# A change to a kernel

A Trainium2 kernel in Tile for eight cores. Each change is traced through the code before it is run; then its result is given, and at the end why.

## The inputs

From the reference program:

~~~python
kernel_name = 'mk_adj_ffn_d2_adj_r2_130863'
~~~

The reference program's inputs, by name, type and shape, before any split over the cores:

~~~text
x: bfloat16 [128, 128, 128]
adj: bfloat16 [128, 128, 128]
L0_gnn_W_w: bfloat16 [128, 128]
L0_gnn_W_b: bfloat16 [128]
L0_gnn_a_w: bfloat16 [256]
L0_gnn_a_b: bfloat16 [1]
L0_ffn_ln_w: bfloat16 [128]
L0_ffn_ln_b: bfloat16 [128]
L0_ffn_W: bfloat16 [128, 128]
L0_ffn_b: bfloat16 [128]
L1_gnn_weight: bfloat16 [256, 128]
L1_gnn_bias: bfloat16 [128]
L1_ffn_Wr: bfloat16 [128, 8]
L1_ffn_br: bfloat16 [8]
L1_ffn_ln_g: bfloat16 [8, 128]
L1_ffn_ln_b: bfloat16 [8, 128]
L1_ffn_W1: bfloat16 [8, 128, 512]
L1_ffn_b1: bfloat16 [8, 512]
L1_ffn_W2: bfloat16 [8, 512, 128]
L1_ffn_b2: bfloat16 [8, 128]
~~~

## The kernel

This version passes the check below. Lines that stand in the diff are not repeated here, as marked.

~~~python
from concourse import mybir
from concourse.masks import make_identity
F32 = mybir.dt.float32
F16 = mybir.dt.float16
BF = mybir.dt.bfloat16
A = mybir.AluOpType
F = mybir.ActivationFunctionType
ET = mybir.EngineType
X_AX = mybir.AxisListType.X
NG = 16
# ... lines 11 to 24 stand in the diff
        "x": (("core_a", "core_b", "hbm"), None, None),
        "adj": (("core_a", "core_b", "hbm"), None, None),
    }
def kernel(tc, ins, outs):
    nc = tc.nc
    out = outs[0]
    with (
        tc.sbuf_pool(name="const", bufs=1) as cp,
        tc.sbuf_pool(name="big", bufs=1) as bp,
# ... lines 34 to 43 stand in the diff
            t = cp.tile(shape, BF, name="l_" + name)
            eng.dma_start(out=t[:], in_=ap)
            return t
        for g in range(NGRP):
            gs = slice(g * GPG, (g + 1) * GPG)
            nc.sync.dma_start(out=xb[:, gs, :], in_=ins["x"][gs, :, :].rearrange("g n d -> n g d"))
            nc.sync.dma_start(out=ab[:, gs, :], in_=ins["adj"][gs, :, :].rearrange("g n d -> n g d"))
        q = nc.scalar
        ww = load(q, "ww", [128, 128], ins["L0_gnn_W_w"][:, :])
        a2 = load(q, "a2", [128, 1], ins["L0_gnn_a_w"][128:256].rearrange("(p o) -> p o", o=1))
        wb = load(q, "wb", [128, 1], ins["L0_gnn_W_b"][:].rearrange("(p o) -> p o", o=1))
        fw = load(q, "fw", [128, 128], ins["L0_ffn_W"][:, :])
        flw = load(q, "flw", [128, 128], ins["L0_ffn_ln_w"][:].partition_broadcast(128))
# ... lines 57 to 74 stand in the diff
        idb = cp.tile([128, 128], BF, name="idb")
        nc.vector.tensor_copy(idb[:], id32[:])
        idh = cp.tile([128, 128], F16, name="idh")
# ... lines 78 to 94 stand in the diff
        def centre_free(src, name):
            m = cp.tile([128, 1], F32, name=name + "m")
            nc.vector.tensor_reduce(m[:], src, X_AX, A.add)
            nc.vector.tensor_scalar(m[:], m[:], -1.0 / 128, None, A.mult)
            o = cp.tile([128, 128], F32, name=name)
            nc.vector.tensor_scalar(o[:], src, m[:, 0:1], None, A.add)
            return o
        wc = centre_free(ww[:], "wc")
        a2f = cp.tile([128, 1], F32, name="a2f")
        nc.vector.tensor_copy(a2f[:], a2[:])
        nc.tensor.matmul(Y[0][:, 0:128], wc[:], id32[:], start=True, stop=True)
        nc.tensor.matmul(Y[0][:, 128:129], wc[:], a2f[:], start=True, stop=True)
        gat_w = cp.tile([128, 129], F16, name="gat_w")
# ... lines 108 to 239 stand in the diff
        def f_mm(g, it):
            nc.tensor.matmul(Y[g][:, :], cmh[:] if it == 0 else ffn_w[:], sn_of[g][:], start=(it == 0), stop=True)
        def f_tanh(g, it):
            st = st_of[g] = {}
            st["t"] = wp.tile([128, T], F16, name="t")
            nc.scalar.activation(st["t"][:], Y[g][:, :], F.Tanh)
        def f_acc(g, it):
            nc.tensor.matmul(Y[g][:, :], id001[:], st_of[g]["t"][:], start=False, stop=True, skip_group_check=True)
        def f_silu(g, it):
            s = st_of[g]["s"] = wp.tile([128, T], F16, name="s")
# ... lines 250 to 258 stand in the diff
        def f_sq(g, it):
            s = st_of[g]["s"]
            q = st_of[g]["sq"] = wp.tile([128, T], BF, name="sq")
# ... lines 262 to 424 stand in the diff
~~~

## The check

Each version is built for the chip and then run in the instruction-level simulator with its race detector on. The run must end, and the outputs must be finite and agree with the reference within bounds. A version can fail by a data race, a semaphore race, a deadlock, NaN or inf, wrong values, a read of memory that it has not written, or a refusal by the build. The simulator fills memory that was never written with NaN and refuses most reads of bytes that still belong to an earlier tile. Tile gives a tile its slot at its first write; tiles of one tag take their slots in the order in which the code first writes them, while other ready work may be reordered; a deadlock over slots is found when the kernel is built.

## Change 1, to the kernel above

~~~diff
--- before.py
+++ after.py
@@ -11,14 +11,15 @@
 GPG = 4
 NGRP = NG // GPG
 T = GPG * 128
+PC = 2 * GPG
 N_IT = 30
 EPS = 1e-5
 PERIOD = 5820
 SCHED = (
+    {"mm": 763, "tanh": 1227, "acc": 1854, "silu": 2346, "s1": 3316, "sq": 2973, "msq": 3995, "s2": 3458, "v": 4198, "pow": 4400, "tr": 5563, "sn": 6035, "bias": 4407},
     {"mm": 2424, "tanh": 2887, "acc": 3600, "silu": 4064, "s1": 4691, "sq": 4691, "msq": 5239, "s2": 5155, "v": 5494, "pow": 5696, "tr": 6850, "sn": 7513, "bias": 5297},
+    {"mm": 3050, "tanh": 3513, "acc": 4140, "silu": 4604, "s1": 5830, "sq": 5571, "msq": 6169, "s2": 6240, "v": 6579, "pow": 6781, "tr": 7940, "sn": 8404, "bias": 8510},
     {"mm": 4848, "tanh": 5346, "acc": 5973, "silu": 6437, "s1": 7116, "sq": 7064, "msq": 7529, "s2": 7528, "v": 7895, "pow": 8097, "tr": 9687, "sn": 10151, "bias": 7258},
-    {"mm": 763, "tanh": 1227, "acc": 1854, "silu": 2346, "s1": 3316, "sq": 2973, "msq": 3995, "s2": 3458, "v": 4198, "pow": 4400, "tr": 5563, "sn": 6035, "bias": 4407},
-    {"mm": 3050, "tanh": 3513, "acc": 4140, "silu": 4604, "s1": 5830, "sq": 5571, "msq": 6169, "s2": 6240, "v": 6579, "pow": 6781, "tr": 7940, "sn": 8404, "bias": 8510},
 )
 def input_shard_spec():
     return {
@@ -34,10 +35,12 @@
         tc.sbuf_pool(name="work", bufs=6) as wp,
         tc.sbuf_pool(name="small", bufs=8) as sp,
         tc.psum_pool(name="pr", bufs=2) as pr,
-        tc.psum_pool(name="pq", bufs=1) as pq,
     ):
         py_cm = tc.psum_pool(name="py", bufs=1)
         py = py_cm.__enter__()
+        pq_cm = tc.psum_pool(name="pq", bufs=1)
+        pq = pq_cm.__enter__()
+        everything = {ET.PE, ET.Activation, ET.DVE, ET.Pool}
         xb = bp.tile([128, NG, 128], BF, name="xb")
         ab = bp.tile([128, NG, 128], BF, name="ab")
         def load(eng, name, shape, ap):
@@ -57,18 +60,20 @@
         flb = load(q, "flb", [128, 128], ins["L0_ffn_ln_b"][:].partition_broadcast(128))
         fb = load(q, "fb", [128, 1], ins["L0_ffn_b"][:].rearrange("(p o) -> p o", o=1))
         q = nc.sync
-        gw = load(q, "gw", [128, 2, 128], ins["L1_gnn_weight"][:, :].rearrange("(k d) f -> d k f", k=2))
-        gb_ = load(q, "gb", [128, 1], ins["L1_gnn_bias"][:].rearrange("(p o) -> p o", o=1))
-        wr = load(q, "wr", [128, 8], ins["L1_ffn_Wr"][:, :])
-        br_bc = load(q, "br", [128, 8], ins["L1_ffn_br"][:].partition_broadcast(128))
         lng = load(q, "lng", [128, 8], ins["L1_ffn_ln_g"][:, :].rearrange("e d -> d e"))
         lnb = load(q, "lnb", [128, 8], ins["L1_ffn_ln_b"][:, :].rearrange("e d -> d e"))
         w1 = load(q, "w1", [128, 8, 512], ins["L1_ffn_W1"][:, :, :].rearrange("e d h -> d e h"))
         b1r = load(q, "b1r", [1, 8 * 512], ins["L1_ffn_b1"][:, :].flatten().rearrange("(o p) -> o p", o=1))
+        gw = load(q, "gw", [128, 2, 128], ins["L1_gnn_weight"][:, :].rearrange("(k d) f -> d k f", k=2))
+        wr = load(q, "wr", [128, 8], ins["L1_ffn_Wr"][:, :])
+        br_bc = load(q, "br", [128, 8], ins["L1_ffn_br"][:].partition_broadcast(128))
         w2 = load(q, "w2", [128, 8, 4, 128], ins["L1_ffn_W2"][:, :, :].rearrange("e (c h) d -> h e c d", c=4))
-        b2sel = cp.tile([32, 4, 128], BF, name="b2sel")
+        gbrow = cp.tile([128, 128], BF, name="gbrow")
+        nc.gpsimd.memset(gbrow[:], 0.0)
+        q.dma_start(out=gbrow[0:1, :], in_=ins["L1_gnn_bias"][:].rearrange("(o p) -> o p", o=1))
+        b2sel = cp.tile([PC * 8, PC, 128], BF, name="b2sel")
         nc.gpsimd.memset(b2sel[:], 0.0)
-        for c in range(4):
+        for c in range(PC):
             q.dma_start(out=b2sel[8 * c:8 * c + 8, c, :], in_=ins["L1_ffn_b2"][:, :])
         id32 = cp.tile([128, 128], F32, name="id32")
         make_identity(nc, id32[:])
@@ -78,17 +83,15 @@
         nc.vector.tensor_copy(idh[:], id32[:])
         id001 = cp.tile([128, 128], F16, name="id001")
         nc.vector.tensor_scalar(id001[:], id32[:], 0.01, None, A.mult)
-        cm32 = cp.tile([128, 128], F32, name="cm32")
-        nc.vector.tensor_scalar(cm32[:], id32[:], -1.0 / 128, None, A.add)
         cmh = cp.tile([128, 128], F16, name="cmh")
-        nc.vector.tensor_copy(cmh[:], cm32[:])
+        nc.vector.tensor_scalar(cmh[:], id32[:], -1.0 / 128, None, A.add)
         def const(name, shape, dt, val):
             t = cp.tile(shape, dt, name=name)
             nc.gpsimd.memset(t[:], val)
             return t
         meanh = const("meanh", [128, 1], F16, 1.0 / 128)
         meanb = const("meanb", [128, 1], BF, 1.0 / 128)
-        mhalf = const("mhalf", [128, 2 * GPG], F32, -0.5)
+        mhalf = const("mhalf", [128, PC], F32, -0.5)
         onesh = const("onesh", [128, T], F16, 1.0)
         onesb = const("onesb", [1, 128], BF, 1.0 / 128)
         Y = [py.tile([128, T], F32, name="Y%d" % g) for g in range(NGRP)]
@@ -108,132 +111,176 @@
         nc.vector.tensor_copy(gat_w[:], Y[0][:, 0:129])
         wbf = cp.tile([128, 1], F32, name="wbf")
         nc.vector.tensor_copy(wbf[:], wb[:])
-        gbf = cp.tile([128, 1], F32, name="gbf")
-        fbias = cp.tile([128, 1], F32, name="fbias")
         ffn_w = cp.tile([128, 128], F16, name="ffn_w")
         fbrow = cp.tile([128, 128], F16, name="fbrow")
         nc.gpsimd.memset(fbrow[:], 0.0)
+        wl = cp.tile([128, 128], F32, name="wl")
+        nc.gpsimd.tensor_tensor(wl[:], fw[:], flw[:], A.mult)
+        wlb = cp.tile([128, 128], F32, name="wlb")
+        nc.gpsimd.tensor_tensor(wlb[:], fw[:], flb[:], A.mult)
         def prep_ffn():
-            wl = cp.tile([128, 128], F32, name="wl")
-            nc.gpsimd.tensor_tensor(wl[:], fw[:], flw[:], A.mult)
             wlc = centre_free(wl[:], "wlc")
-            wlb = cp.tile([128, 128], F32, name="wlb")
-            nc.gpsimd.tensor_tensor(wlb[:], fw[:], flb[:], A.mult)
+            fbias = cp.tile([128, 1], F32, name="fbias")
             nc.vector.tensor_reduce(fbias[:], wlb[:], X_AX, A.add)
             nc.vector.tensor_tensor(fbias[:], fbias[:], fb[:], A.add)
-            nc.tensor.matmul(Y[1][:, 0:128], wlc[:], id32[:], start=True, stop=True)
-            nc.vector.tensor_copy(ffn_w[:], Y[1][:, 0:128])
-            nc.tensor.matmul(Y[1][0:1, 128:256], fbias[:], id32[:], start=True, stop=True)
-            nc.vector.tensor_copy(fbrow[0:1, :], Y[1][0:1, 128:256])
+            p = pr.tile([128, T], F32, name="PR")
+            nc.tensor.matmul(p[:, 0:128], wlc[:], id32[:], start=True, stop=True)
+            nc.tensor.matmul(p[0:1, 128:256], fbias[:], id32[:], start=True, stop=True)
+            nc.scalar.copy(ffn_w[:], p[:, 0:128])
+            nc.scalar.copy(fbrow[0:1, :], p[0:1, 128:256])
         gnn_w = cp.tile([128, 256], F16, name="gnn_w")
         wrh = cp.tile([128, 8], F16, name="wrh")
         def prep_gnn():
-            nc.gpsimd.tensor_copy(gbf[:], gb_[:])
             p = pr.tile([128, T], F32, name="PR")
             nc.tensor.matmul(p[:, 0:256], cmh[:], gw[:].rearrange("p k f -> p (k f)"), start=True, stop=True)
             nc.tensor.matmul(p[:, 256:264], cmh[:], wr[:], start=True, stop=True)
-            nc.vector.tensor_copy(gnn_w[:], p[:, 0:256])
-            nc.vector.tensor_copy(wrh[:], p[:, 256:264])
+            nc.scalar.copy(gnn_w[:], p[:, 0:256])
+            nc.scalar.copy(wrh[:], p[:, 256:264])
         w1h = cp.tile([128, 8, 512], F16, name="w1h")
         lsub = cp.tile([128, 8], F32, name="lsub")
         lngf = cp.tile([128, 8], F32, name="lngf")
+        me = cp.tile([128, 8, 128], F16, name="me")
+        def prep_me():
+            nc.gpsimd.tensor_copy(lngf[:], lng[:])
+            nc.gpsimd.tensor_tensor(lsub[:], lnb[:], lng[:], A.subtract)
+            nc.gpsimd.tensor_scalar(lsub[:], lsub[:], 1.0 / 128, None, A.mult)
+            for e in range(8):
+                nc.gpsimd.tensor_scalar(me[:, e, :], id32[:], lngf[:, e:e + 1], lsub[:, e:e + 1], A.mult, A.add)
         def prep_expert(e):
-            if e == 0:
-                nc.gpsimd.tensor_copy(lngf[:], lng[:])
-                nc.gpsimd.tensor_tensor(lsub[:], lnb[:], lng[:], A.subtract)
-                nc.gpsimd.tensor_scalar(lsub[:], lsub[:], 1.0 / 128, None, A.mult)
-            m = wp.tile([128, 128], F16, name="me")
-            nc.gpsimd.tensor_scalar(m[:], id32[:], lngf[:, e:e + 1], lsub[:, e:e + 1], A.mult, A.add)
             p = pr.tile([128, T], F32, name="PR")
-            nc.tensor.matmul(p[:], m[:], w1[:, e, :], start=True, stop=False)
+            nc.tensor.matmul(p[:], me[:, e, :], w1[:, e, :], start=True, stop=False)
             nc.tensor.matmul(p[:], onesb[:], b1r[:, e * 512:(e + 1) * 512], start=False, stop=True)
-            nc.vector.tensor_copy(w1h[:, e, :], p[:])
-        def rsqrt(v, dtype, n=GPG):
+            evac(e, w1h[:, e, :], p[:])
+        def evac(which, dst, src):
+            if which % 2 == 0:
+                nc.scalar.copy(dst, src)
+            else:
+                nc.vector.tensor_copy(dst, src)
+        def pow_half(v, dtype, n=GPG):
             r = sp.tile([128, n], dtype, name="rs%d" % n + str(dtype))
             nc.gpsimd.tensor_tensor(r[:], v, mhalf[:, 0:n], A.pow)
             return r
-        def stats1(sT):
-            sq = wp.tile([128, T], BF, name="sq")
-            nc.vector.tensor_tensor(sq[:], sT, sT, A.mult)
-            q = pq.tile([128, 64], F32, name="Q1")
-            for c in range(GPG):
-                nc.tensor.matmul(q[:, c:c + 1], sT[:, c * 128:(c + 1) * 128], meanh[:], start=True, stop=True)
-            msq = sp.tile([128, GPG], F32, name="msq")
-            nc.scalar.activation(msq[:], q[:, 0:GPG], F.Square)
-            return sq, msq
-        def stats2(sq):
-            q = pq.tile([128, 64], F32, name="Q2")
-            for c in range(GPG):
-                nc.tensor.matmul(q[:, 8 + c:9 + c], sq[:, c * 128:(c + 1) * 128], meanb[:], start=True, stop=True)
-            return q[:, 8:8 + GPG]
-        def var_eps(m2, msq):
-            v = sp.tile([128, GPG], F32, name="v")
-            nc.vector.scalar_tensor_tensor(v[:], m2, EPS, msq[:], op0=A.add, op1=A.subtract)
-            return v
-        def var0(sT):
-            sq, msq = stats1(sT)
-            m2 = stats2(sq)
-            d = sp.tile([128, GPG], F32, name="d0")
-            nc.vector.tensor_tensor(d[:], m2, msq[:], A.subtract)
-            return d
-        def variance(sT):
-            d = var0(sT)
-            v = sp.tile([128, GPG], F32, name="v")
-            nc.vector.tensor_scalar(v[:], d[:], 0.0, EPS, A.max, A.add)
-            return v
+        def chunk(ap, c):
+            return ap[:, c * 128:(c + 1) * 128]
+        def comb(ap, j):
+            return ap.rearrange("p (i j) -> p j i", j=GPG)[:, j, :]
         def bcast(r16):
             rb = pr.tile([128, T], F16, name="PR")
             for c in range(GPG):
-                nc.tensor.transpose(rb[:, c * 128:(c + 1) * 128], r16[:, c:c + 1].to_broadcast([128, 128]), idh[:])
+                nc.tensor.transpose(chunk(rb[:], c), r16[:, c:c + 1].to_broadcast([128, 128]), idh[:])
             return rb
         def scale(sT, rb):
             sn = wp.tile([128, T], F16, name="sn")
             nc.vector.tensor_tensor(sn[:], sT, rb[:], A.mult)
             return sn
-        XT = [bp.tile([128, T], F16, name="XT%d" % g) for g in range(NGRP)]
+        def per_chunk(ap, w):
+            return ap.rearrange("p (c o) -> p c o", o=1).to_broadcast([128, ap.shape[1], w])
+        def pair_var(st, srcs, pick=chunk, extra=None, extra2=None):
+            def a():
+                st["sq"] = []
+                for sT in srcs():
+                    sq = wp.tile([128, T], BF, name="sq")
+                    nc.vector.tensor_tensor(sq[:], sT, sT, A.mult)
+                    st["sq"].append(sq)
+                q = st["q1"] = pq.tile([128, 128], F32, name="Q1")
+                for i, sT in enumerate(srcs()):
+                    for c in range(GPG):
+                        k = i * GPG + c
+                        nc.tensor.matmul(q[:, k:k + 1], pick(sT, c), meanh[:], start=True, stop=True)
+                        if extra is not None:
+                            extra(q, k, pick(sT, c))
+            def b():
+                m = st["msq"] = sp.tile([128, PC], F32, name="pmsq")
+                nc.scalar.activation(m[:], st["q1"][:, 0:PC], F.Square)
+                if extra2 is not None:
+                    extra2()
+                q = st["q2"] = pq.tile([128, 128], F32, name="Q2")
+                for i, sq in enumerate(st["sq"]):
+                    for c in range(GPG):
+                        k = i * GPG + c
+                        nc.tensor.matmul(q[:, k:k + 1], pick(sq[:], c), meanb[:], start=True, stop=True)
+            def c():
+                d = st["d"] = sp.tile([128, PC], F32, name="d0")
+                nc.vector.tensor_tensor(d[:], st["q2"][:, 0:PC], st["msq"][:], A.subtract)
+            return [a, b, c]
+        def clamp_pow(st, key, eps, dtype):
+            v = sp.tile([128, PC], F32, name="v" + key)
+            nc.vector.tensor_scalar(v[:], st["d"][:], 0.0, eps, A.max, A.add)
+            st[key] = pow_half(v[:], dtype, PC)
+        def weave(*tracks):
+            items = [(lag + i, n, f) for n, (lag, fs) in enumerate(tracks) for i, f in enumerate(fs)]
+            for _, _, f in sorted(items, key=lambda z: z[:2]):
+                f()
+        XT = bp.tile([128, NG * 128], F16, name="XT")
+        xT = bp.tile([128, NG * 128], F16, name="xT")
         adjT = bp.tile([128, NG, 128], BF, name="adjT")
-        def gat(g):
-            gs = slice(g * GPG, (g + 1) * GPG)
-            ps = pr.tile([128, T], BF, name="PR")
-            for c in range(GPG):
-                nc.tensor.transpose(ps[:, c * 128:(c + 1) * 128], xb[:, g * GPG + c, :], idb[:])
-            xT = wp.tile([128, T], F16, name="xT")
-            nc.vector.tensor_copy(xT[:], ps[:])
-            ps = pr.tile([128, T], BF, name="PR")
-            for c in range(GPG):
-                nc.tensor.transpose(ps[:, c * 128:(c + 1) * 128], ab[:, g * GPG + c, :], idb[:])
-            nc.scalar.copy(adjT[:, gs, :].rearrange("p g i -> p (g i)"), ps[:])
-            v = variance(xT[:])
-            r = rsqrt(v[:], F32)
-            h = Y[g][:, :].rearrange("p (c d) -> p c d", c=GPG)
-            q = pq.tile([128, 64], F32, name="Q1")
-            for c in range(GPG):
-                nc.tensor.matmul(h[:, c, :], xT[:, c * 128:(c + 1) * 128], gat_w[:, 0:128], start=True, stop=True)
-                nc.tensor.matmul(q[:, c:c + 1], xT[:, c * 128:(c + 1) * 128], gat_w[:, 128:129], start=True, stop=True)
-            f = sp.tile([128, GPG], F32, name="f")
-            nc.vector.tensor_tensor(f[:], q[:, 0:GPG], r[:], A.mult)
-            Eb = sp.tile([128, GPG], BF, name="Eb")
-            nc.scalar.activation(Eb[:], f[:], F.Exp)
-            rE = sp.tile([128, GPG], F32, name="rE")
-            nc.vector.tensor_tensor(rE[:], Eb[:], r[:], A.mult)
-            hE = wp.tile([128, GPG, 128], BF, name="hE")
-            nc.vector.tensor_tensor(hE[:], h, rE[:].rearrange("p (c o) -> p c o", o=1).to_broadcast([128, GPG, 128]), A.mult)
-            n = Y[g][:, :]
-            den = pr.tile([128, T], F32, name="PR")
-            for c in range(GPG):
-                cs = slice(c * 128, (c + 1) * 128)
-                nc.tensor.matmul(den[:, cs], Eb[:, c:c + 1].to_broadcast([128, 128]), adjT[:, g * GPG + c, :], start=True, stop=True)
-                nc.tensor.matmul(n[:, cs], hE[:, c, :], adjT[:, g * GPG + c, :], start=True, stop=True)
-            rd = wp.tile([128, T], F32, name="rd")
-            nc.vector.reciprocal(rd[:], den[:])
-            nd = wp.tile([128, T], F32, name="nd")
-            nc.vector.tensor_tensor(nd[:], n, rd[:], A.mult)
-            nc.vector.scalar_tensor_tensor(XT[g][:], nd[:], wbf[:, 0:1], xT[:], op0=A.add, op1=A.add)
         sn_of = {}
-        def normT(g):
-            v = variance(XT[g][:])
-            r = rsqrt(v[:], F16)
-            sn_of[g] = scale(XT[g][:], bcast(r[:]))
+        def gsl(ap, g):
+            return ap[:, g * T:(g + 1) * T]
+        def gat(p):
+            st = {}
+            grp = (2 * p, 2 * p + 1)
+            def tr_x():
+                for g in grp:
+                    ps = pr.tile([128, T], BF, name="PR")
+                    for c in range(GPG):
+                        nc.tensor.transpose(chunk(ps[:], c), xb[:, g * GPG + c, :], idb[:])
+                    nc.scalar.copy(gsl(xT, g), ps[:])
+            def tr_adj():
+                for g in grp:
+                    ps = pr.tile([128, T], BF, name="PR")
+                    for c in range(GPG):
+                        nc.tensor.transpose(chunk(ps[:], c), ab[:, g * GPG + c, :], idb[:])
+                    nc.vector.tensor_copy(adjT[:, g * GPG:(g + 1) * GPG, :].rearrange("p g i -> p (g i)"), ps[:])
+            def logit(q, k, xc):
+                nc.tensor.matmul(q[:, 16 + k:17 + k], xc, gat_w[:, 128:129], start=True, stop=True)
+            def hmm():
+                clamp_pow(st, "r", EPS, F32)
+                for g in grp:
+                    for c in range(GPG):
+                        nc.tensor.matmul(chunk(Y[g], c), chunk(gsl(xT, g), c), gat_w[:, 0:128], start=True, stop=True)
+            def soft():
+                f = sp.tile([128, PC], F32, name="f")
+                nc.vector.tensor_tensor(f[:], st["q1"][:, 16:16 + PC], st["r"][:], A.mult)
+                st["E"] = sp.tile([128, PC], BF, name="Eb")
+                nc.scalar.activation(st["E"][:], f[:], F.Exp)
+                rE = sp.tile([128, PC], F32, name="rE")
+                nc.vector.tensor_tensor(rE[:], st["E"][:], st["r"][:], A.mult)
+                st["hE"] = []
+                for i, g in enumerate(grp):
+                    hE = wp.tile([128, GPG, 128], BF, name="hE")
+                    nc.vector.tensor_tensor(hE[:], Y[g][:, :].rearrange("p (c d) -> p c d", c=GPG), per_chunk(rE[:, i * GPG:(i + 1) * GPG], 128), A.mult)
+                    st["hE"].append(hE)
+            def agg():
+                q = pq.tile([128, 128], F32, name="Q2")
+                for k in range(PC):
+                    nc.tensor.matmul(q[:, k:k + 1], adjT[:, p * PC + k, :], st["E"][:, k:k + 1], start=True, stop=True)
+                rd = sp.tile([128, PC], F32, name="rd")
+                nc.vector.reciprocal(rd[:], q[:, 0:PC])
+                st["o"] = []
+                for i, g in enumerate(grp):
+                    for c in range(GPG):
+                        nc.tensor.matmul(chunk(Y[g], c), adjT[:, g * GPG + c, :], st["hE"][i][:, c, :], start=True, stop=True)
+                    o = wp.tile([128, GPG, 128], F16, name="go")
+                    nc.vector.tensor_tensor(o[:], Y[g][:, :].rearrange("p (c d) -> p c d", c=GPG), per_chunk(rd[:, i * GPG:(i + 1) * GPG], 128), A.mult)
+                    st["o"].append(o)
+            def back():
+                for i, g in enumerate(grp):
+                    ps = pr.tile([128, T], F32, name="PR")
+                    for c in range(GPG):
+                        nc.tensor.matmul(chunk(ps[:], c), xb[:, g * GPG + c, :], idb[:], start=True, stop=False)
+                        nc.tensor.matmul(chunk(ps[:], c), st["o"][i][:, c, :], idh[:], start=False, stop=True)
+                    nc.scalar.activation(gsl(XT, g), ps[:], F.Identity, bias=wbf[:, 0:1])
+            return [tr_x, tr_adj] + pair_var(st, lambda: [gsl(xT, g) for g in grp], extra=logit) + [hmm, soft, agg, back]
+        def norm(p):
+            st = {}
+            grp = (2 * p, 2 * p + 1)
+            def pw():
+                clamp_pow(st, "rh", EPS, F16)
+            def ap():
+                for i, g in enumerate(grp):
+                    sn_of[g] = scale(gsl(XT, g), bcast(st["rh"][:, i * GPG:(i + 1) * GPG]))
+            return pair_var(st, lambda: [gsl(XT, g) for g in grp]) + [pw, ap]
         st_of = {}
         def f_bias(g, it):
             nc.tensor.matmul(Y[g][:, :], fbrow[:], onesh[:], start=True, stop=False)
@@ -250,9 +297,9 @@
             nc.scalar.activation(s[:], Y[g][:, :], F.Silu)
         def f_s1(g, it):
             s = st_of[g]["s"]
-            q = st_of[g]["q1"] = pq.tile([128, 64], F32, name="Q1")
+            q = st_of[g]["q1"] = pq.tile([128, 128], F32, name="Q1")
             for c in range(GPG):
-                nc.tensor.matmul(q[:, c:c + 1], s[:, c * 128:(c + 1) * 128], meanh[:], start=True, stop=True)
+                nc.tensor.matmul(q[:, c:c + 1], chunk(s, c), meanh[:], start=True, stop=True)
         def f_msq(g, it):
             m = st_of[g]["msq"] = sp.tile([128, GPG], F32, name="msq")
             nc.scalar.activation(m[:], st_of[g]["q1"][:, 0:GPG], F.Square)
@@ -262,163 +309,207 @@
             nc.vector.tensor_tensor(q[:], s[:], s[:], A.mult)
         def f_s2(g, it):
             sq = st_of[g]["sq"]
-            q = st_of[g]["q2"] = pq.tile([128, 64], F32, name="Q2")
+            q = st_of[g]["q2"] = pq.tile([128, 128], F32, name="Q2")
             for c in range(GPG):
-                nc.tensor.matmul(q[:, c:c + 1], sq[:, c * 128:(c + 1) * 128], meanb[:], start=True, stop=True)
+                nc.tensor.matmul(q[:, c:c + 1], chunk(sq, c), meanb[:], start=True, stop=True)
         def f_v(g, it):
             st = st_of[g]
             v = st["v"] = sp.tile([128, GPG], F32, name="v")
             nc.vector.scalar_tensor_tensor(v[:], st["q2"][:, 0:GPG], EPS, st["msq"][:], op0=A.add, op1=A.subtract)
         def f_pow(g, it):
-            st_of[g]["r"] = rsqrt(st_of[g]["v"][:], F16)
+            st_of[g]["r"] = pow_half(st_of[g]["v"][:], F16)
         def f_tr(g, it):
             st_of[g]["rb"] = bcast(st_of[g]["r"])
         def f_sn(g, it):
             sn_of[g] = scale(st_of[g]["s"][:], st_of[g]["rb"])
         STAGE = {"bias": f_bias, "mm": f_mm, "tanh": f_tanh, "acc": f_acc, "silu": f_silu, "s1": f_s1, "msq": f_msq,
                  "sq": f_sq, "s2": f_s2, "v": f_v, "pow": f_pow, "tr": f_tr, "sn": f_sn}
-        def ffn_end(g):
-            y = Y[g][:, :]
-            nc.tensor.matmul(y, ffn_w[:], sn_of[g][:], start=True, stop=True)
-            nc.vector.scalar_tensor_tensor(XT[g][:], y, fbias[:, 0:1], XT[g][:], op0=A.add, op1=A.add)
-        def gnn(g):
-            sn = sn_of[g]
-            p2 = Y[g][:, :]
-            for c in range(GPG):
-                cs = slice(c * 128, (c + 1) * 128)
-                nc.tensor.matmul(p2[:, cs], sn[:, cs], gnn_w[:, 128:256], start=True, stop=True)
-            p2s = wp.tile([128, T], BF, name="p2s")
-            nc.scalar.copy(p2s[:], p2)
-            o = pr.tile([128, T], F32, name="PR")
-            nc.tensor.matmul(o[:], gnn_w[:, 0:128], sn[:], start=True, stop=False)
-            for c in range(GPG):
-                cs = slice(c * 128, (c + 1) * 128)
-                nc.tensor.matmul(o[:, cs], p2s[:, cs], adjT[:, g * GPG + c, :], start=False, stop=(c == GPG - 1))
-            ro = wp.tile([128, T], F16, name="ro")
-            nc.scalar.activation(ro[:], o[:], F.Relu, bias=gbf[:, 0:1])
-            nc.vector.tensor_tensor(XT[g][:], XT[g][:], ro[:], A.add)
+        def ffn_end(p):
+            grp = (2 * p, 2 * p + 1)
+            def mm():
+                for g in grp:
+                    nc.tensor.matmul(Y[g][:, :], fbrow[:], onesh[:], start=True, stop=False)
+                    nc.tensor.matmul(Y[g][:, :], idh[:], gsl(XT, g), start=False, stop=False)
+                    nc.tensor.matmul(Y[g][:, :], ffn_w[:], sn_of[g][:], start=False, stop=True)
+            def ev():
+                for g in grp:
+                    evac(g, gsl(XT, g), Y[g][:, :])
+            return [mm, ev]
+        def gnn(p):
+            st = {}
+            grp = (2 * p, 2 * p + 1)
+            def p2():
+                st["p2"] = []
+                for g in grp:
+                    for c in range(GPG):
+                        nc.tensor.matmul(chunk(Y[g], c), chunk(sn_of[g], c), gnn_w[:, 128:256], start=True, stop=True)
+                    t = wp.tile([128, T], BF, name="p2s")
+                    evac(g, t[:], Y[g][:, :])
+                    st["p2"].append(t)
+            def o1():
+                st["o"] = []
+                for g in grp:
+                    o = pr.tile([128, T], F32, name="PR")
+                    nc.tensor.matmul(o[:], gbrow[:], onesh[:], start=True, stop=False)
+                    nc.tensor.matmul(o[:], gnn_w[:, 0:128], sn_of[g][:], start=False, stop=False)
+                    st["o"].append(o)
+            def o2():
+                for i, g in enumerate(grp):
+                    for c in range(GPG):
+                        nc.tensor.matmul(chunk(st["o"][i], c), chunk(st["p2"][i], c), adjT[:, g * GPG + c, :], start=False, stop=(c == GPG - 1))
+            def res():
+                for i, g in enumerate(grp):
+                    o = st["o"][i]
+                    if i == 0:
+                        ro = wp.tile([128, T], F16, name="ro")
+                        nc.scalar.activation(ro[:], o[:], F.Relu)
+                        st["ro"] = ro
+                    else:
+                        nc.vector.scalar_tensor_tensor(gsl(XT, g), o[:], 0.0, gsl(XT, g), op0=A.max, op1=A.add)
+                nc.vector.tensor_tensor(gsl(XT, grp[0]), gsl(XT, grp[0]), st["ro"][:], A.add)
+            return [p2, o1, o2, res]
         xc_of = {}
         gate_of = {}
+        gT_of = {}
         X = bp.tile([128, NG, 128], F32, name="X")
-        def route(g):
-            gs = slice(g * GPG, (g + 1) * GPG)
-            xT = XT[g]
-            q = pq.tile([128, 64], F32, name="Q1")
-            for c in range(GPG):
-                nc.tensor.matmul(q[:, 16 + c * 8:24 + c * 8], xT[:, c * 128:(c + 1) * 128], wrh[:], start=True, stop=True)
-            qs = sp.tile([128, GPG, 8], F32, name="qs")
-            nc.scalar.copy(qs[:], q[:, 16:16 + GPG * 8].rearrange("p (c e) -> p c e", e=8))
-            d = var0(xT[:])
-            vv = sp.tile([128, 2, GPG], F32, name="vv")
-            nc.vector.tensor_scalar(vv[:, 0, :], d[:], 0.0, EPS, A.max, A.add)
-            dm = sp.tile([128, GPG], F32, name="dm")
-            nc.vector.tensor_scalar(dm[:], d[:], 0.0, 1.0 + EPS, A.max, A.mult)
-            nc.vector.tensor_scalar(vv[:, 1, :], dm[:], EPS * EPS, None, A.add)
-            r = rsqrt(vv[:].rearrange("p a b -> p (a b)"), F32, 2 * GPG)
-            rh = sp.tile([128, GPG], F16, name="rh")
-            nc.vector.tensor_copy(rh[:], r[:, GPG:2 * GPG])
-            sn = scale(xT[:], bcast(rh[:]))
-            pc = Y[g][:, :]
-            nc.tensor.matmul(pc, cmh[:], sn[:], start=True, stop=True)
-            xc = bp.tile([128, T], F16, name="xc%d" % g)
-            nc.scalar.activation(xc[:], pc, F.Copy, bias=1.0)
-            xc_of[g] = xc
-            l = sp.tile([128, GPG, 8], F32, name="l")
-            bc = lambda ap: ap.rearrange("p (c o) -> p c o", o=1).to_broadcast([128, GPG, 8])
-            nc.gpsimd.tensor_tensor(l[:], qs[:], bc(r[:, 0:GPG]), A.mult)
-            brx = br_bc[:].rearrange("p (o e) -> p o e", o=1).to_broadcast([128, GPG, 8])
-            nc.gpsimd.tensor_tensor(l[:], l[:], brx, A.add)
-            m1 = sp.tile([128, GPG], F32, name="m1")
-            nc.vector.tensor_reduce(m1[:], l[:], X_AX, A.max)
-            e1 = sp.tile([128, GPG, 8], F32, name="e1")
-            nc.vector.tensor_tensor(e1[:], l[:], bc(m1[:]), A.is_ge)
-            l2 = sp.tile([128, GPG, 8], F32, name="l2")
-            nc.vector.scalar_tensor_tensor(l2[:], e1[:], -1e30, l[:], op0=A.mult, op1=A.add)
-            m2 = sp.tile([128, GPG], F32, name="m2")
-            nc.vector.tensor_reduce(m2[:], l2[:], X_AX, A.max)
-            e2 = sp.tile([128, GPG, 8], F32, name="e2")
-            nc.vector.tensor_tensor(e2[:], l2[:], bc(m2[:]), A.is_ge)
-            dd = sp.tile([128, GPG], F32, name="dd")
-            nc.gpsimd.tensor_tensor(dd[:], m2[:], m1[:], A.subtract)
-            th = sp.tile([128, GPG], F32, name="th")
-            nc.scalar.activation(th[:], dd[:], F.Tanh, scale=0.5)
-            wa = sp.tile([128, GPG], F32, name="wa")
-            nc.gpsimd.tensor_scalar(wa[:], th[:], -0.5, 0.5, A.mult, A.add)
-            wb_ = sp.tile([128, GPG], F32, name="wb")
-            nc.gpsimd.tensor_scalar(wb_[:], th[:], 0.5, 0.5, A.mult, A.add)
-            nc.gpsimd.tensor_tensor(e1[:], e1[:], bc(wa[:]), A.mult)
-            nc.gpsimd.tensor_tensor(e2[:], e2[:], bc(wb_[:]), A.mult)
-            gate = bp.tile([128, GPG, 8], F32, name="gate%d" % g)
-            nc.gpsimd.tensor_tensor(gate[:], e1[:], e2[:], A.add)
-            gate_of[g] = gate
-            gb = sp.tile([128, 32], BF, name="gb")
-            nc.gpsimd.tensor_copy(gb[:], gate[:].rearrange("p c e -> p (c e)"))
-            pt = pq.tile([32, 128], BF, name="Q2")
-            nc.tensor.transpose(pt[:], gb[:], idb[:])
-            gT = sp.tile([32, 128], BF, name="gT")
-            nc.vector.tensor_copy(gT[:], pt[:])
+        def route(p):
+            st = {}
+            grp = (2 * p, 2 * p + 1)
+            bc = lambda ap: per_chunk(ap, 8)
+            def logit(q, k, xc):
+                nc.tensor.matmul(q[:, 16 + 8 * k:24 + 8 * k], xc, wrh[:], start=True, stop=True)
+            def pw():
+                clamp_pow(st, "r12", EPS * EPS / (1.0 + EPS), F16)
+                clamp_pow(st, "r1", EPS, F32)
+            def copy_q():
+                qs = st["qs"] = sp.tile([128, PC, 8], F32, name="qs")
+                nc.scalar.copy(qs[:], st["q1"][:, 16:16 + PC * 8].rearrange("p (c e) -> p c e", e=8))
+            def ap():
+                for i, g in enumerate(grp):
+                    rb = bcast(st["r12"][:, i * GPG:(i + 1) * GPG])
+                    sn = wp.tile([128, T], F16, name="sn")
+                    nc.vector.tensor_tensor(sn[:].rearrange("p (j i) -> p j i", j=GPG), gsl(XT, g).rearrange("p (i j) -> p j i", j=GPG),
+                                            rb[:].rearrange("p (j i) -> p j i", j=GPG), A.mult)
+                    nc.tensor.matmul(Y[g][:, :], cmh[:], sn[:], start=True, stop=True)
+            def xcs():
+                for i, g in enumerate(grp):
+                    xc = xc_of[g] = bp.tile([128, T], F16, name="xc%d" % g)
+                    if i == 0:
+                        nc.scalar.activation(xc[:], Y[g][:, :], F.Copy, bias=1.0, scale=(1.0 + EPS) ** -0.5)
+                    else:
+                        nc.vector.tensor_scalar(xc[:], Y[g][:, :], (1.0 + EPS) ** -0.5, 1.0, A.mult, A.add)
+            def gate():
+                l = sp.tile([128, PC, 8], F32, name="l")
+                nc.vector.tensor_tensor(l[:], st["qs"][:], bc(st["r1"][:]), A.mult)
+                nc.vector.tensor_tensor(l[:], l[:], br_bc[:].rearrange("p (o e) -> p o e", o=1).to_broadcast([128, PC, 8]), A.add)
+                m1 = sp.tile([128, PC], F32, name="m1")
+                nc.vector.tensor_reduce(m1[:], l[:], X_AX, A.max)
+                e1 = sp.tile([128, PC, 8], F32, name="e1")
+                nc.vector.tensor_tensor(e1[:], l[:], bc(m1[:]), A.is_ge)
+                l2 = sp.tile([128, PC, 8], F32, name="l2")
+                nc.vector.scalar_tensor_tensor(l2[:], e1[:], -1e30, l[:], op0=A.mult, op1=A.add)
+                m2 = sp.tile([128, PC], F32, name="m2")
+                nc.vector.tensor_reduce(m2[:], l2[:], X_AX, A.max)
+                e2 = sp.tile([128, PC, 8], F32, name="e2")
+                nc.vector.tensor_tensor(e2[:], l2[:], bc(m2[:]), A.is_ge)
+                dd = sp.tile([128, PC], F32, name="dd")
+                nc.vector.tensor_tensor(dd[:], m2[:], m1[:], A.subtract)
+                th = sp.tile([128, PC], F32, name="th")
+                nc.scalar.activation(th[:], dd[:], F.Tanh, scale=0.5)
+                st.update(e1=e1, e2=e2, th=th)
+            def gate2():
+                e1, e2, th = st["e1"], st["e2"], st["th"]
+                wa = sp.tile([128, PC], F32, name="wa")
+                nc.vector.tensor_scalar(wa[:], th[:], -0.5, 0.5, A.mult, A.add)
+                wb_ = sp.tile([128, PC], F32, name="wb")
+                nc.vector.tensor_scalar(wb_[:], th[:], 0.5, 0.5, A.mult, A.add)
+                nc.vector.tensor_tensor(e1[:], e1[:], bc(wa[:]), A.mult)
+                nc.vector.tensor_tensor(e2[:], e2[:], bc(wb_[:]), A.mult)
+                gt = gate_of[p] = bp.tile([128, PC, 8], F32, name="gate%d" % p)
+                nc.vector.tensor_tensor(gt[:], e1[:], e2[:], A.add)
+                gb = sp.tile([128, PC * 8], BF, name="gb")
+                nc.gpsimd.tensor_copy(gb[:], gt[:].rearrange("p c e -> p (c e)"))
+                st["gb"] = gb
+            def gate3():
+                pt = pr.tile([PC * 8, 128], BF, name="PR")
+                nc.tensor.transpose(pt[:], st["gb"][:], idb[:])
+                gT = gT_of[p] = bp.tile([PC * 8, 128], BF, name="gT%d" % p)
+                nc.vector.tensor_copy(gT[:], pt[:])
+            core = pair_var(st, lambda: [gsl(XT, g) for g in grp], comb, logit, copy_q) + [pw, ap, xcs]
+            return core, [gate, gate2, gate3]
+        def residual(g):
             pb = pr.tile([128, GPG, 128], F32, name="PR")
-            for c in range(GPG):
-                nc.tensor.matmul(pb[:, c, :], xT[:, c * 128:(c + 1) * 128], idh[:], start=True, stop=False)
-                nc.tensor.matmul(pb[:, c, :], gT[:], b2sel[:, c, :], start=False, stop=True)
-            nc.vector.tensor_copy(X[:, gs, :], pb[:])
-        def expert(g, e):
-            xc, gate = xc_of[g], gate_of[g]
-            hs = []
-            for k in range(2):
-                hp = ph.tile([128, 2, T], F32, name="hp")
-                for j in range(2):
-                    hc = 2 * k + j
-                    nc.tensor.matmul(hp[:, j, :], w1h[:, e, hc * 128:(hc + 1) * 128], xc[:], start=True, stop=True)
-                h = wp.tile([128, 2, T], F16, name="h")
-                nc.scalar.activation(h[:], hp[:], F.Gelu)
-                hs.append(h)
-            yp = pr.tile([128, GPG, 128], F32, name="PR")
-            for c in range(GPG):
-                for hc in range(4):
-                    nc.tensor.matmul(yp[:, c, :], hs[hc // 2][:, hc % 2, c * 128:(c + 1) * 128], w2[:, e, hc, :], start=(hc == 0), stop=(hc == 3))
-            for c in range(GPG):
-                k = g * GPG + c
-                nc.vector.scalar_tensor_tensor(X[:, k, :], yp[:, c, :], gate[:, c, e:e + 1], X[:, k, :], op0=A.mult, op1=A.add)
-        for g in range(NGRP):
-            gat(g)
-            if g == 0:
-                prep_ffn()
-        for g in range(NGRP):
-            normT(g)
-        for e in range(8):
-            prep_expert(e)
-        prep_gnn()
+            for j in range(GPG):
+                nc.tensor.matmul(pb[:, j, :], comb(gsl(XT, g), j), idh[:], start=True, stop=False)
+                nc.tensor.matmul(pb[:, j, :], gT_of[g // 2][:], b2sel[:, (g % 2) * GPG + j, :], start=False, stop=True)
+            nc.vector.tensor_copy(X[:, g * GPG:(g + 1) * GPG, :], pb[:])
+        tail = [prep_gnn] + [lambda e=e: prep_expert(e) for e in range(8)]
+        prep_me()
+        weave((0, gat(0) + norm(0)), (2, gat(1) + norm(1)), (4, [prep_ffn]), (10, tail))
         events = []
         for it in range(N_IT):
             for g in range(NGRP):
                 for name, off in SCHED[g].items():
                     if name != "bias" or it < N_IT - 1:
                         events.append((it * PERIOD + off, name, g, it))
-        with tc.manual_schedule(engines={ET.PE, ET.Activation, ET.DVE, ET.Pool}):
+        with tc.manual_schedule(engines=everything):
             for _, name, g, it in sorted(events):
                 STAGE[name](g, it)
-        for g in range(NGRP):
-            ffn_end(g)
-            normT(g)
-            gnn(g)
-            route(g)
+        gates = []
+        with tc.manual_schedule(engines=everything):
+            tracks = []
+            for p in range(2):
+                core, gt = route(p)
+                tracks.append((p, ffn_end(p) + norm(p) + gnn(p) + core))
+                gates += gt
+            weave(*tracks)
+        pq_cm.__exit__(None, None, None)
         py_cm.__exit__(None, None, None)
-        ph_cm = tc.psum_pool(name="ph", bufs=2)
+        ph_cm = tc.psum_pool(name="ph", bufs=3, reuse_waits="tile")
         ph = ph_cm.__enter__()
-        mine = bp.tile([128, NG, 128], BF, name="mine")
-        every = bp.tile([128, 8, NG * 128], BF, name="every")
-        for g in range(NGRP):
-            for e in range(8):
-                expert(g, e)
-            gs = slice(g * GPG, (g + 1) * GPG)
-            nc.gpsimd.tensor_copy(mine[:, gs, :], X[:, gs, :])
-        with tc.collective(replica_groups=[list(range(8))], shared_outs=[every[:]], sems=1) as cc:
-            (recv,) = cc.sems
-            cc.remote_dma_broadcast_einops(every[:], mine[:].rearrange("p g d -> p (g d)"), remote_sem=recv, repeat="R p f -> S p R f")
-            cc.wait_inc(recv, 16, acquire=[every[:]])
-        nc.sync.dma_start(
-            out=out[:, :, :].rearrange("(r g) n d -> n (r g) d", r=8),
-            in_=every[:].rearrange("p r (g d) -> p (r g) d", d=128),
-        )
+        hs_of = {}
+        every = [bp.tile([128, 8, T], BF, name="every%d" % g) for g in range(NGRP)]
+        outv = out[:, :, :].rearrange("a n d -> (a n d)").rearrange("(r g p f) -> g p r f", r=8, g=NGRP, p=128)
+        def up(g, e):
+            hs_of[(g, e)] = []
+            for k in range(2):
+                hp = ph.tile([128, 2, T], F32, name="hp")
+                for j in range(2):
+                    hc = 2 * k + j
+                    nc.tensor.matmul(hp[:, j, :], w1h[:, e, hc * 128:(hc + 1) * 128], xc_of[g][:], start=True, stop=True)
+                h = wp.tile([128, 2, T], F16, name="h")
+                nc.scalar.activation(h[:], hp[:], F.Gelu)
+                hs_of[(g, e)].append(h)
+        def down(g, e):
+            hs = hs_of.pop((g, e))
+            if e == 0:
+                residual(g)
+            yp = pr.tile([128, GPG, 128], F32, name="PR")
+            for j in range(GPG):
+                for hc in range(4):
+                    nc.tensor.matmul(yp[:, j, :], chunk(hs[hc // 2][:, hc % 2, :], j), w2[:, e, hc, :], start=(hc == 0), stop=(hc == 3))
+            dst = X
+            if e == 7:
+                dst = bp.tile([128, GPG, 128], BF, name="mine%d" % g)
+            for j in range(GPG):
+                k = g * GPG + j
+                nc.vector.scalar_tensor_tensor(dst[:, j if e == 7 else k, :], yp[:, j, :], gate_of[g // 2][:, (g % 2) * GPG + j, e:e + 1], X[:, k, :], op0=A.mult, op1=A.add)
+            return dst
+        def send(g, mine):
+            with tc.collective(replica_groups=[list(range(8))], shared_outs=[every[g][:]], sems=1) as cc:
+                (recv,) = cc.sems
+                cc.remote_dma_broadcast_einops(every[g][:], mine[:].rearrange("p j d -> p (j d)"), remote_sem=recv, repeat="R p f -> S p R f")
+                cc.wait_inc(recv, 16, acquire=[every[g][:]])
+            nc.sync.dma_start(out=outv[g], in_=every[g][:])
+        units = [(g, e) for g in range(NGRP) for e in range(8)]
+        with tc.manual_schedule(engines={ET.PE, ET.Activation, ET.DVE}):
+            up(*units[0])
+            for f in gates:
+                f()
+            for i, u in enumerate(units):
+                if i + 1 < len(units):
+                    up(*units[i + 1])
+                dst = down(*u)
+                if u[1] == 7:
+                    send(u[0], dst)
         ph_cm.__exit__(None, None, None)
~~~

### Trace

**1. Hunks in order.**
- H1: adds `PC = 8` and permutes the four `SCHED` rows.
- H2: opens `pq` by hand after `py`.
- H3: reorders the loads, adds `gbrow`, and makes `b2sel` [64, 8, 128].
- H4: writes `cmh` directly; `mhalf` becomes 8 wide.
- H5: preparation moves to `PR` tiles, adds `me`, and pairs groups via `pair_var`, `gat`, `norm`, `weave`.
- H6: Q1 becomes [128,128].
- H7: rewrites `ffn_end`, `gnn` and `route`; tokens are picked with stride 4.
- H8: two new manual schedules; `ph` has 3 slots; four collectives write `every0..3`.

**2. PSUM banks.** First phase: `PR` 2, `Y0..Y3` 4, `Q1` and `Q2` 1 each, so 8. Both `pq` and `py` exit, in stack order, before `ph` opens. Each `hp` is [128,2,512] F32 = 4 KiB = 2 banks, so 3 slots take 6, plus `PR` 2 is 8. Both phases fit exactly. The route logits survive the close because `copy_q` moves them to `qs`; `gate` reads only `qs` and `r1`.

**3. SBUF.** Constants come to about 45 KB. The big pool is about 71 KB, of which `every` is 4 × 8192 = 32768. Work tags are eight of 1024 plus `h` 2048, times 6 = 61440. Small tags are about 2 KB times 8, or 17 KB. The total is about 194 KB against 208 KiB, so no space failure.

**4. The permuted rows.** Do Q1 lifetimes still not overlap? By offset modulo 5820: g3 s1 1296, msq 1709; g0 3316, 3995; g1 4691, 5239; g2 10, 349. These are disjoint. Q2: g0 3458 to 4198, g1 5155 to 5494, g2 6240 to 6579, g3 7528 to 7895, also disjoint. `PR` goes tr 5563 to sn 6035, then 6850 to 7513, and so on. For g0, bias 4407 follows silu 2346 and precedes the next mm 6583; for g2, bias 8510 precedes mm 8870. Four initial `sn` are held, and mm g0 at 763 frees one before sn at 6035; six slots suffice.

**5. Q1 in the two `gat` tracks.** Track 0 runs a=2, b=3, c=4, hmm=5, soft=6; track 1 is lagged by 2, so its `a` is at 4. `soft` reads `st["q1"][:, 16:16 + PC]`, so pair 1's Q1 is written in code before pair 0's is last read, with one slot. Is that a cycle? No manual schedule covers this part, so pair 0's hmm and soft may run ahead. They need pair 0's Q2, its pow result and Y, none of which waits on pair 1's Q1. Q2 order is p0 b (3), p1 b (5), p0 agg (7), p1 agg (9), p0 norm (10). p1 b needs p1 a, which needs p0 soft; p0 agg then follows. `PR` order is transposes, `prep_ffn`, back at 8 and 10, `prep_gnn`, experts, and `norm` at 13 and 15; no holder waits on a later `PR`. The order is acyclic.

**6. `gat` arithmetic.** `agg` gives out[i,d] = sum over j of adjT[j,i] hE[j,d], and q[i] the matching denominator; `o` is their quotient per partition. `back` adds x transposed and o transposed in one chunk. Does the next chunk's `start=True` spoil it? The Trainium skill says `first_mm` clears the bank's bits and leaves data. Each chunk finishes its two matmuls before the next start, so the sums stand. `wbf` enters as bias on d.

**7. `PR` in the second manual schedule.** Steps for track 0: o1=8, o2=9, res=10; track 1 is one later. Pair 0 holds both `PR` slots from 8 to 10, and pair 1's o1 is emitted at 9. On PE the order is p0 o2, then p1 o1, which waits. The release comes from p0 `res` on ACT and DVE, fed by p0 o2, already ahead on PE. Nothing on ACT or DVE before p0 `res` depends on p1 o1. With order kept per engine, as the `engines=` argument suggests, the wait ends. A scheduler demanding one global order would block here; the printed lines do not settle that. Q1 is safe: at step 3 and at 12, pair 0's `b` reads it before pair 1's `a` writes; Q2 likewise at 4 and 13.

**8. `ffn_end` and `gnn`.** One start on `fbrow`, then `idh`·XT, then `ffn_w`·sn, all on the same 512 columns: one group. `gbrow` is zero but for row 0, written by DMA after its memset, so with `onesh` it adds the bias. Mixed BF and F16 operands already occur in `prep_gnn`. `o` starts once and accumulates. `res` computes relu by ACT for i=0 and by `op0=A.max` for i=1; the results agree.

**9. Route.** The old factor is (d(1+e)+e²)^-0.5; the new is (d + e²/(1+e))^-0.5 times (1+e)^-0.5, identical. `comb` maps token 4i+j to chunk j, partition i. `sn`, `xc`, gate, `residual` and `yp` all use that order. Logit columns end at 16+64 = 80 of 128. `gT` has 64 rows 8k+e, and `b2sel[8c:8c+8, c, :]` with index `(g % 2) * GPG + j` selects the right bias.

**10. Expert phase.** `h` has at most four live of six. At e=7 the target is `mine`, laid out p, j, d = tokens 4p+j. `outv` splits (r g p f) as 8·4·128·512 = 2097152 = 128·128·128, and f = 512 is four tokens, so the output order is restored. `gb` is copied on Pool, outside this manual set, from a DVE result; PE waits only on that. The one PSUM operand of each new DVE instruction is legal.

**11. Collectives.** Each has its own `every%d` and keeps `wait_inc(recv, 16, acquire=...)`, the old count; the output DMA follows the acquire. Whether successive `sems=1` collectives share a semaphore is not printed; the Trainium skill does not say.

**12. Weighing.** No certain fault was found. The riskiest new access is pair 1's `o1` into `PR`, closed by pair 0's `nc.scalar.activation(ro[:], o[:], F.Relu)` and the DVE `res`, neither of which sits behind it. Next is the repeated collective inside a manual schedule. The forecast is a pass, with a slot deadlock as the main alternative.

Verdict before the run: it passes the check (chance of passing: 73 in 100).

### Result

The version passed the check.

## Why change 1 passed

A near version deadlocked:

~~~text
concourse.bass_interp.DeadlockException: Deadlock detected!
Tile Q1_4661 (needed by I-4662, InstMatmult from kernel.py::189) is waiting for a slot of tag 'Q1' (without tag= or offset=, a tile's tag is its name) of pool 'pq' (bufs=1); all of that tag's slots are held by Q1_4625.
If the tiles on a line above must be live at the same time, raise bufs= for their tag or give some of them another tag.
Core 0, ins I-4663, InstMatmult from kernel.py::378 deadlocked waiting for instruction I-4662, InstMatmult from kernel.py::189 to start in instruction I-4663
[cut]
~~~

From that version to this one (the hunks that bear on the fault; 2 others are left out):

~~~diff
--- before.py
+++ after.py
@@ -176,5 +176,5 @@
         def per_chunk(ap, w):
             return ap.rearrange("p (c o) -> p c o", o=1).to_broadcast([128, ap.shape[1], w])
-        def pair_var(st, srcs, pick=chunk, extra=None):
+        def pair_var(st, srcs, pick=chunk, extra=None, extra2=None):
             def a():
                 st["sq"] = []
@@ -193,4 +193,6 @@
                 m = st["msq"] = sp.tile([128, PC], F32, name="pmsq")
                 nc.scalar.activation(m[:], st["q1"][:, 0:PC], F.Square)
+                if extra2 is not None:
+                    extra2()
                 q = st["q2"] = pq.tile([128, 128], F32, name="Q2")
                 for i, sq in enumerate(st["sq"]):
@@ -380,9 +382,13 @@
                 clamp_pow(st, "r12", EPS * EPS / (1.0 + EPS), F16)
                 clamp_pow(st, "r1", EPS, F32)
-            def ap():
+            def copy_q():
                 qs = st["qs"] = sp.tile([128, PC, 8], F32, name="qs")
                 nc.scalar.copy(qs[:], st["q1"][:, 16:16 + PC * 8].rearrange("p (c e) -> p c e", e=8))
-                for i, g in enumerate(grp):
-                    sn = scale(gsl(XT, g), bcast(st["r12"][:, i * GPG:(i + 1) * GPG], comb))
+            def ap():
+                for i, g in enumerate(grp):
+                    rb = bcast(st["r12"][:, i * GPG:(i + 1) * GPG])
+                    sn = wp.tile([128, T], F16, name="sn")
+                    nc.vector.tensor_tensor(sn[:].rearrange("p (j i) -> p j i", j=GPG), gsl(XT, g).rearrange("p (i j) -> p j i", j=GPG),
+                                            rb[:].rearrange("p (j i) -> p j i", j=GPG), A.mult)
                     nc.tensor.matmul(Y[g][:, :], cmh[:], sn[:], start=True, stop=True)
             def xcs():
@@ -430,5 +436,5 @@
                 gT = gT_of[p] = bp.tile([PC * 8, 128], BF, name="gT%d" % p)
                 nc.vector.tensor_copy(gT[:], pt[:])
-            core = pair_var(st, lambda: [gsl(XT, g) for g in grp], comb, logit) + [pw, ap, xcs]
+            core = pair_var(st, lambda: [gsl(XT, g) for g in grp], comb, logit, copy_q) + [pw, ap, xcs]
             return core, [gate, gate2, gate3]
         def residual(g):
~~~

The tightest place is tag `Q1` of `pq`, with `bufs=1`, inside `with tc.manual_schedule(engines=everything)`. There two `route` tracks, one step apart, share a single slot. In `weave`, pair 1's `a`, which first writes its Q1, is emitted right after pair 0's `b` and before pair 0's `c`, `pw` and `ap`.

Reads of pair 0's Q1 that stand in `b` or earlier cannot wait on pair 1's Q1. Both reads stand there: `b` runs the Square on `st["q1"][:, 0:PC]` and then `extra2()`, which is `copy_q`, reading `st["q1"][:, 16:16 + PC * 8]` on the scalar engine. The slot is then free.

In the near version that copy stood in `ap`. Pair 1's Q1 matmul then stood on the tensor engine ahead of pair 0's Q2 matmuls' successors, including the transposes of `bcast` in `ap`, while the slot's last reader was emitted later. The message shows this: `Q1_4661` waits, all slots are held by `Q1_4625`, and another instruction waits for `InstMatmult` I-4662 to start. The message does not name the remaining link, but the printed lines do. Pair 1's `b`, emitted before pair 0's `ap`, puts its Square of pair 1's Q1 on the scalar engine ahead of the copy. That Square waits for the matmuls that wait for the slot, and the slot waits for the copy behind the Square.

The rule comes from the message: a tile of a one-slot tag waits until its holder is released.

On a chip. No chip run of this version is shown, and a pass in the simulator leaves that open.

The trace in hindsight. The forecast was right. Step 7 decided it with "Q1 is safe", and step 2 had already named `copy_q`; the reason holds, though the step blamed `PR` more.

Step 2 is false in "`gate` reads only `qs` and `r1`": it also reads `br_bc`, though nothing in PSUM.

Step 1 is false in "`mhalf` becomes 8 wide": it was `2 * GPG`, which is already 8, and only the name `PC` is new. Its H8 is also no hunk of its own: the diff prints seven, and those lines end the seventh.

Step 4's offsets recount correctly: 4691 and 5239 for g1, 7116 − 5820 = 1296 and 7529 − 5820 = 1709 for g3.

The pass settles in the checker the doubts on `PR` order and on successive `sems=1` collectives. On the latter, `wait_inc` itself holds no engine in the manual schedule. Step 7's per-engine order was a guess; step 11 rested on unprinted lines.

To carry over. When interleaved tracks share a one-slot PSUM tag under a manual schedule, check that the last read of each tile is emitted before the other track's first write of that tag, or at least that nothing ahead of that read on its own engine, and nothing that the read itself needs from any engine, waits for that write.
